# A change to a kernel

A Trainium2 kernel in raw Bass. Each change is traced through the code before it is run; then its result is given, and at the end why.

## The inputs

From the reference program:

~~~python
kernel_name = 'mk_seq_preln_d1_jaxref_r8_167e5a'
~~~

The reference program's inputs, by name, type and shape:

~~~text
L0_attn_x: float32 [2, 1024, 128]
L0_attn_Wq: float32 [128, 128]
L0_attn_bq: float32 [128]
L0_attn_Wk: float32 [128, 128]
L0_attn_bk: float32 [128]
L0_attn_Wv: float32 [128, 128]
L0_attn_bv: float32 [128]
L0_attn_Wo: float32 [128, 128]
L0_attn_bo: float32 [128]
L0_attn_rel_emb: float32 [32, 16]
L0_ffn_router_w: float32 [8, 128]
L0_ffn_router_b: float32 [8]
L0_ffn_w1: float32 [8, 128, 512]
L0_ffn_b1: float32 [8, 512]
L0_ffn_w2: float32 [8, 512, 128]
L0_ffn_b2: float32 [8, 128]
L0_ffn_gamma: float32 [128]
L0_ffn_beta: float32 [128]
~~~

## The kernel

This version passes the check below. Parts that the changes do not touch are left out, as marked.

~~~python
from contextlib import ExitStack
import numpy as np
import concourse.bass as bass
from concourse import mybir
F32 = mybir.dt.float32
BF16 = mybir.dt.bfloat16
FP16 = mybir.dt.float16
ALU = mybir.AluOpType
ACT = mybir.ActivationFunctionType
AX = mybir.AxisListType
B, N, D, H, HD = 2, 1024, 128, 16, 8
F = 512
NBUCKET, MAXDIST = 32, 128
SCALE = float(HD) ** -0.5
EPS = 1e-5
TILES = B * N // 128
TPB = N // 128
HG = 4
GPB = H // HG
# ... lines 20 to 27 stand in the diff
BSC = 64.0
LSC = 2048.0
# ... lines 30 to 35 stand in the diff
def step_cols(ic, jb):
    off = max(0, jb * 128 - ic * IC)
# ... lines 38 to 58 left out
NSM = 3
SPLIT = {SPLIT0: 0, NU - 2: 1}
assert NU % NSM == 0
NEAR0, NEAR1 = 176, 240
def near_cols(ic, jb):
    i0 = ic * IC + step_cols(ic, jb)[0]
# ... lines 65 to 76 left out
def places():
    pts, t = [], 0.0
    for s in range(NSTEP):
        ic, jb = STEPS[(s + 1) % NSTEP]
        half = 2 * step_cols(ic, jb)[1] + (640 if near_cols(ic, jb) else 0)
# ... lines 82 to 85 left out
    out, own, done = {}, {}, 0.0
    for u in range(NU):
        at = t * (S_START + (S_END - S_START) * done / sum(costs[:-1]))
        if u == NU - 1:
            at = t * M1_AT
        done += costs[u]
        s, pos = next((s, pos) for c, s, pos in pts if c > at % t)
        (own if at >= t else out).setdefault((s, pos), []).append(u)
# ... lines 94 to 104 stand in the diff
    for u in range(OWN0 + 2, NU - 1):
        own.setdefault(slots[(u - OWN0 - 2) * len(slots) // (NU - 3 - OWN0)], []).append(u)
    own[slots[-1]].append(NU - 1)
# ... lines 108 to 122 left out
LAST_BANK = BANKS2[-1]
# ... lines 124 to 136 left out
def build(nc, x, early, late, vectors, table, out):
    ctx = ExitStack()
    with ctx:
        def sb(name, shape, dt=F32):
            return ctx.enter_context(nc.sbuf_tensor(name, shape, dt))
        def sem(name):
            return ctx.enter_context(nc.semaphore(name))
        X = sb("X", [128, TILES, D])
        XN = sb("XN", [128, TILES, D])
        xnT = sb("xnT", [128, B, N])
        QS = sb("QS", [128, B, 2, NPART, N], BF16)
# ... lines 148 to 153 stand in the diff
        VG = sb("VG", [128, 2, TPB, HG, 2 * HD])
        PT = sb("PT", [128, 3, HG, IC])
        OT = sb("OT", [128, G, N])
        FM = sb("FM", [128, TPB, HG, 3])
        NM = sb("NM", [128, 2, 16])
# ... lines 159 to 183 stand in the diff
        rs = sb("rs", [128, TILES])
        U = sb("U", [128, 2, IC])
        Z = sb("Z", [128, 2, IC])
        mhalf = sb("mhalf", [128, 4])
        work = QS[:, :, :, :, :].rearrange("p b q a n -> p (b q a n)").bitcast(F32)
        X1 = work[:, 4 * IC:8 * IC].rearrange("p (t d) -> p t d", d=D)
        T2 = [work[:, 8 * IC:9 * IC], work[:, 9 * IC:10 * IC]] + [
            OT[:, 0:1, c * IC:(c + 1) * IC].rearrange("p o n -> p (o n)") for c in range(2)]
# ... lines 192 to 209 stand in the diff
        s_var = sem("s_var")
        s_sd = sem("s_sd")
        s_xn = sem("s_xn")
# ... lines 213 to 233 stand in the diff
        s_smr = sem("s_smr")
        s_smf = sem("s_smf")
        s_dm = sem("s_dm")
        s_ms = sem("s_ms")
        s_md = [sem(f"s_md{i}") for i in range(2)]
# ... lines 239 to 254 left out
        e_v3 = sem("e_v3"); e_r3 = sem("e_r3")
        e_sc = sem("e_sc")
# ... lines 257 to 304 stand in the diff
                for h in range(HG):
                    r0 = 32 * hg + HD * h
                    sp.dma_start(DEN[r0:r0 + HD, b, c0:c1], OT[32 * h + HD:32 * h + 2 * HD, g, c0:c1]).then_inc(done, 16)
# ... lines 308 to 344 stand in the diff
                move_m(1 - p, 0, g + 1)
                sp.wait_ge(s_str, 2 * NSTEP * g + 2 * (FIRST_STEP[1] + 4))
                load_half(g + 2, p, 0)
                for k in sums[1:]:
# ... lines 349 to 360 stand in the diff
            gather_all(5)
            move_m(1, 1, G - 1)
            gather_all(6)
            for c in range(2):
                sp.wait_ge(s_ov, 2 + 2 * (G - 1) + c + 1)
                gather(G - 1, c * IC, (c + 1) * IC, s_g[2 + c])
            ov = out.rearrange("b (t p) d -> p (b t) d", p=128)
            for c in range(4):
                sp.wait_ge(e_u, c + 1)
                sp.dma_start(ov[:, 4 * c:4 * c + 4, :],
                             U[:, c % 2, :].rearrange("p (t d) -> p t d", t=4)).then_inc(e_out[c % 2], 16)
            sp.wait_ge(e_out[0], 32)
# ... lines 373 to 386 stand in the diff
                                      VA[:, bass.ds(g, 1), :, :].rearrange("p o t (h d) -> p (o t) h d", d=HD)
# ... lines 388 to 412 stand in the diff
            pool.wait_ge(s_xn, 4)
            for t in range(TILES):
                nc.gpsimd.tensor_tensor(X[:, t, :], X[:, t, :], rows[:, 1, :], ALU.add).then_inc(s_xb, 1)
            pool.wait_ge(s_v, 4)
            for r in range(0, G // 2 - 1):
                for p in range(2):
# ... lines 419 to 424 stand in the diff
                np2[0] += 1
                ins.then_inc(s_p2, 1)
                pool.wait_ge(s_p2, np2[0])
            def rstd(c, dst, ready, done, n):
# ... lines 429 to 431 left out
                nc.gpsimd.tensor_tensor(dst[:, 4 * c:4 * c + 4], v, mhalf[:, :], ALU.pow).then_inc(done, 1)
            def add_rows(c):
                pool.wait_ge(e_pe["t"], c + 1)
                t = T2[c].rearrange("p (t d) -> p t d", d=D)
                nc.gpsimd.tensor_tensor(t, t, rows[:, 4:5, :].broadcast_to([128, 4, D]), ALU.add).then_inc(e_tb, 1)
                x1 = X1[:, 4 * c:4 * c + 4, :]
                nc.gpsimd.tensor_tensor(x1, x1, rows[:, 3:4, :].broadcast_to([128, 4, D]), ALU.add).then_inc(e_xb, 1)
# ... lines 439 to 448 left out
            add_rows(3)
            rstd(2, rs, e_v3, e_r3, 3)
# ... lines 451 to 495 stand in the diff
                    act.wait_ge(s_str, 2 * NSTEP * g + 2 * s + q + 1)
                    if q == 0:
                        act.wait_ge(s_pv, NSTEP * g + s + 1)
                    nc.scalar.activation(PT[:, s % 3, 2 * q:2 * q + 2, off:off + w],
                                         ST[:, q, :, off:off + w], ACT.Exp).then_inc(s_exp, 1)
            def sums(g, ic):
                act.wait_ge(s_pv, NSTEP * g + 3 + (NSTEP if ic else FIRST_STEP[1]))
# ... lines 503 to 516 left out
            def task(n):
                kind, c = TASKS2[n]
                bank = ps[:, BANKS2[n], :]
                if kind == "t":
                    act.wait_ge(e_pe["t"], c + 1)
                    nc.scalar.copy(tT[:, c % 2, :], bank).then_inc(e_tTs, 1)
                elif kind[0] == "h":
                    f = int(kind[1])
# ... lines 525 to 531 stand in the diff
                    group(2 * r + p)
            group(G - 2)
# ... lines 534 to 537 left out
        def _(dve):
            n0 = [0]
            def own(ins):
# ... lines 541 to 604 stand in the diff
                wait_apart(dve, s_smr, NU * g + k + 1)
                if u[0] == "m":
                    half = u[1]
                    nc.vector.tensor_copy(mrow[:, half, :], bank.bitcast(BF16)[0:8, 0:IC]).then_inc(s_smf, 1)
                    return
                ib, heads = u[1], u[2]
                if u[0] == "far":
                    w, piece = u[4], u[5]
                    nc.vector.tensor_reduce(FM[:, ib, heads[0]:heads[-1] + 1, piece],
                                            bank[:, 0:w * len(heads)].rearrange("p (h n) -> p h n", n=w),
                                            AX.X, ALU.max).then_inc(s_smf, 1)
# ... lines 616 to 623 left out
                if k in SPLIT:
                    half = SPLIT[k]
# ... lines 626 to 630 left out
                    nc.vector.tensor_reduce(nm, fm, AX.X, ALU.max, negate=True).then_inc(s_dm, 1)
# ... lines 632 to 635 left out
                    nc.vector.tensor_tensor(m1, nm3, m0, ALU.subtract).then_inc(s_ms, 1)
            def units(g, p, with_reciprocals=False):
                dve.wait_ge(s_nb, g)
                for k in range(NU - 1):
                    unit(g, p, k)
                    if with_reciprocals and k in RECIP_AFTER:
                        i = RECIP_AFTER.index(k)
                        if i == 0:
# ... lines 644 to 650 stand in the diff
                unit(0, 0, k, direct=True)
            for r in range(0, G // 2 - 1):
# ... lines 653 to 664 left out
            def invert(c, part, parts):
                w = IC // parts
                if c >= 2:
                    dve.wait_ge(s_g[1], 128 * (GPB - 1))
# ... lines 669 to 671 left out
            def normalise(c):
# ... lines 673 to 675 left out
                nc.vector.tensor_tensor(num, num, DEN[:, c // 2, (c % 2) * IC:(c % 2 + 1) * IC],
                                        ALU.mult).then_inc(e_at, 1)
# ... lines 678 to 684 left out
            def residual(c):
                dve.wait_ge(e_pe["y"], c + 1)
                nc.vector.tensor_tensor(X1[:, 4 * c:4 * c + 4, :].rearrange("p t d -> p (t d)"),
                                        ps[:, BANKS2[TASKS2.index(("y", c))], :],
                                        X[:, 4 * c:4 * c + 4, :].rearrange("p t d -> p (t d)"), ALU.add).then_inc(e_x1, 1)
# ... lines 690 to 698 left out
            def ffn_sum(c):
                got = (ps[:, LAST_BANK:LAST_BANK + 4, 0:128] if c == 3 else
# ... lines 701 to 703 left out
                nc.vector.tensor_tensor(Z[:, c % 2, :].rearrange("p (t d) -> p t d", d=D), got,
                                        T2[c].rearrange("p (t d) -> p t d", d=D),
                                        ALU.add).then_inc(e_z, 1)
# ... lines 707 to 751 left out
            ffn_sum(3)
            scaled(3)
# ... lines 754 to 762 stand in the diff
                    last = nc.tensor.transpose(ps[:, BANK["T", b, half], i * 128:(i + 1) * 128],
                                               XN[:, b * TPB + 4 * half + i, :], idf[:, :])
                last.then_inc(s_tp, 1)
            def task_qk(b, c, qk):
                pe.wait_ge(s_xt, 2 * b + c + 1)
                nc.tensor.matmul(ps[:, BANK["QK"[qk], b, c], :], (wq_s, wk_s)[qk][:, :],
                                 xnT[:, b, c * IC:(c + 1) * IC], start=True, stop=True).then_inc(s_tp, 1)
            def task_v(b, half):
                for i in range(4):
                    j0 = (4 * half + i) * 128
                    last = nc.tensor.matmul(ps[:, BANK["V", b, half], i * 128:(i + 1) * 128],
                                            xnT[:, b, j0:j0 + 128], wv_s[:, :], start=True, stop=True)
                last.then_inc(s_tp, 1)
            def task_qks(b, c):
# ... lines 777 to 804 stand in the diff
                u = UNITS[k]
                bank = SM[:, k % NSM, :]
                pe.wait_ge(s_smf, NU * g + k + 1)
                if u[0] == "m":
                    half = u[1]
                    pe.wait_ge(s_ms, 2 * g + half + 1)
# ... lines 811 to 827 left out
            def scores(g, p, s, q):
                ic, jb = STEPS[s]
# ... lines 830 to 836 stand in the diff
                                            KA[0:KST, p, jb // 4, h, (jb % 4) * 128:(jb % 4 + 1) * 128],
                                            QA[0:KST, p, ic, h, off:off + w], start=True, stop=not near,
# ... lines 839 to 841 left out
            def biases(p, s):
                ic, jb = STEPS[s]
                off, w = step_cols(ic, jb)
                near = near_cols(ic, jb)
                for q in range(2 if near else 0):
                    for h in range(2 * q, 2 * q + 2):
                        for c, u0, n in near:
                            for e in range(2):
                                r0 = 64 * c + 32 * e
                                last = nc.tensor.matmul(ST[r0:r0 + 32, q, h % 2, off:off + n], flb[:, 32 * e:32 * e + 32],
                                                        TT[:, p, h, u0:u0 + n], start=False, stop=True,
                                                        skip_group_check=True)
                    last.then_inc(s_str, 1)
            def values(g, p, s):
                ic, jb = STEPS[s]
                off, w = step_cols(ic, jb)
                if jb == 0:
                    pe.wait_ge(s_ov, 2 * g + ic + 2)
# ... lines 860 to 865 left out
            def task(n):
                kind, c = TASKS2[n]
                bank = ps[:, BANKS2[n], :]
                if n == 0:
                    pe.wait_ge(s_late, 16)
                    pe.wait_ge(s_smf, NSM + NU * G)
                if BANKS2[n] >= 6 and n < len(WITHIN) + 8:
                    pe.wait_ge(s_ov, 2 + 2 * G)
# ... lines 874 to 893 left out
                else:
# ... lines 895 to 899 left out
                    order = ([(f, i) for f in range(4) for i in range(4)] if c == 3 else
# ... lines 901 to 906 left out
                last.then_inc(e_pe[kind[0]], 1)
            def group(g, p, load, last=False, first=False):
                def s_units_at(s, pos):
                    for k in (OWN_UNITS0 if first else OWN_UNITS).get((s, pos), []):
                        unit(g, p, k)
# ... lines 912 to 918 stand in the diff
                        at = (g, p, s + 1)
# ... lines 920 to 926 stand in the diff
                    if at:
                        scores(*at, 1)
# ... lines 929 to 934 left out
                    s_units_at(s, 2)
                    if last:
# ... lines 937 to 967 stand in the diff
                for p in range(2):
                    group(2 * r + p, p, r + 1 + p)
            group(G - 2, 0, G // 2)
            group(G - 1, 1, 0, last=True)
            for n in range(len(WITHIN), len(TASKS2)):
                if n == len(WITHIN):
                    pe.wait_ge(s_exp, 2 + 2 * NSTEP * G)
                task(n)
# ... lines 976 to 995 stand in the diff
    large = exact + (np.log(np.maximum(n, 1).astype(np.float32) / np.float32(exact))
                     / np.float32(np.log(MAXDIST / exact)) * np.float32(NBUCKET - exact)).astype(np.int32)
    return np.where(n < exact, np.maximum(n, 0), np.minimum(large, NBUCKET - 1))
def _constants():
    n = np.arange(BW) - 127
    oh = np.zeros((NBUCKET, BW), np.float32)
# ... lines 1002 to 1021 stand in the diff
    import numpy as _np
    import concourse.bacc as _bacc
    from concourse import mybir as _mybir
    from concourse.bass_utils import run_bass_kernel_spmd as _run
    onehot, mask, flip = _constants()
    col = lambda v: _np.asarray(v).reshape(-1, D).T
    order = _np.arange(D).reshape(GPB, HG, HD).transpose(0, 2, 1).reshape(-1)
# ... lines 1029 to 1043 stand in the diff
    ins, feed = {}, {}
    for k, a in arrays.items():
        ins[k] = nc.dram_tensor("in_" + k, a.shape, _mybir.dt.from_np(a.dtype), kind="ExternalInput").ap()
# ... lines 1047 to 1051 left out
~~~

## The check

Each version is built for the chip and then run in the instruction-level simulator with its race detector on. The run must end, and the outputs must be finite and agree with the reference within bounds. A version can fail by a data race, a semaphore race, a deadlock, NaN or inf, wrong values, a read of memory that it has not written, or a refusal by the build. The simulator fills memory that was never written with NaN and refuses most reads of bytes that still belong to an earlier tile.

## Change 1, to the kernel above

~~~diff
--- before.py
+++ after.py
@@ -20,8 +20,8 @@
 G = B * GPB
 NPART = 3
 ROWS = NPART * NPART * HD
-KS = 96
-MROW = 96
+KS = ROWS
+MROW = ROWS
 KST = MROW + 2
 IC = 512
 NEG = -1.0e30
@@ -30,6 +30,7 @@
 MASK16 = -60000.0
 BW = 384
 NEARU = 240
+XC = BW // 128
 STEPS = [(ic, jb) for ic in range(N // IC) for jb in range(4 * (ic + 1))]
 NSTEP = len(STEPS)
 FIRST_STEP = {ic: STEPS.index((ic, 0)) for ic in range(N // IC)}
@@ -94,11 +95,11 @@
     return out, own
 S_START, S_END, M1_AT = 0.15, 1.03, 1.06
 NEXT_UNITS, OWN_UNITS = places()
-QK_AT = {3: (0, 0), 5: (0, 1), 8: (1, 0), 10: (1, 1)}
-REMAINDER_AT = {6: (0, 0), 8: (0, 1), 11: (1, 0), 13: (1, 1)}
-FLIP_AT = {14: 2, 15: 3, 16: 4, 18: 5, 19: 6, 20: 7}
+QK_AT = {1: (0, 0), 3: (0, 1), 5: (1, 0), 7: (1, 1)}
+REMAINDER_AT = {4: (0, 0), 6: (0, 1), 8: (1, 0), 10: (1, 1)}
+V_AT = {9: 0, 11: 1}
 RECIP_AFTER = (6, 14, 22, 30)
-OWN0 = 25
+OWN0 = 17
 def places0():
     own, out = {}, {}
     slots = [(s, pos) for s in range(FIRST_STEP[1] - 1) for pos in range(3)]
@@ -148,6 +149,7 @@
         QA = sb("QA", [128, 2, 2, HG, IC], BF16)
         KA = sb("KA", [128, 2, 2, HG, IC], BF16)
         TT = sb("TT", [128, 2, HG, NEARU], FP16)
+        TL = sb("TL", [128, NEARU, H], FP16)
         NB = sb("NB", [128, 2, HG, 256], BF16)
         NBH = sb("NBH", [128, H, 256], BF16)
         VA = sb("VA", [128, G, TPB, HG * HD])
@@ -159,25 +161,26 @@
         MC = sb("MC", [128, 2, 4, 2, HG], BF16)
         mrow = sb("mrow", [8, 2, IC], BF16)
         junk = sb("junk", [128, NSM, HG, 256], BF16)
+        eps = sb("eps", [128, 1])
         idb = sb("idb", [128, 128], BF16)
         flb = sb("flb", [128, 64 + 128], BF16)
         warm = sb("warm", [128, 1])
         tmp4 = sb("tmp4", [128, TILES])
-        early_s = sb("early_s", [128, 5 * D + 64 + 8])
+        early_s = sb("early_s", [128, 5 * D + 64 + 8 + 2 * XC])
         wq_s, wk_s, wv_s, idf = (early_s[:, i * D:(i + 1) * D] for i in range(4))
         flp = early_s[:, 4 * D:5 * D + 64]
         cols = early_s[:, 5 * D + 64:5 * D + 72]
+        mk_s = early_s[:, 5 * D + 72:5 * D + 72 + 2 * XC].rearrange("p (a c o) -> p a c o", a=2, o=1)
         late_s = sb("late_s", [128, D + 2 * F])
         wo_s, w1_s = late_s[:, 0:D], late_s[:, D:D + F]
         w2_s = late_s[:, D + F:D + 2 * F].rearrange("p (t d) -> p t d", d=D)
         rows = sb("rows", [128, 5, D])
-        table_s = sb("table_s", [NBUCKET, H + 4 * BW])
+        table_s = sb("table_s", [NBUCKET, H + 2 * BW])
         emb_s = table_s[:, 0:H]
         oh_s = table_s[:, H:H + 2 * BW].rearrange("p (a x) -> p a x", a=2)
-        mk_s = table_s[0:H, H + 2 * BW:H + 4 * BW].rearrange("p (a x) -> p a x", a=2)
-        Ff = sb("Ff", [H, BW])
-        F16 = sb("F16", [H, 2, BW], FP16)
-        Fr = sb("Fr", [H, BW], BF16)
+        Ff = sb("Ff", [128, XC, H])
+        F16 = sb("F16", [128, 2, XC, H], FP16)
+        Fr = sb("Fr", [128, XC, H], BF16)
         st6 = sb("st6", [128, TILES, 6])
         mv = sb("mv", [128, TILES, 2])
         sd = sb("sd", [128, TILES])
@@ -192,18 +195,21 @@
         tT = work[:, 10 * IC:12 * IC].rearrange("p (c n) -> p c n", c=2)
         hid = [work[:, 0:4 * IC],
                KA[:, 0:1, :, :, :].rearrange("p o c h n -> p (o c h n)").bitcast(F32)]
-        R = PT[:, 1:3, :, :]
-        rev = PT[:, 0, :, :].rearrange("p h n -> p (h n)").bitcast(BF16).rearrange("p (h c) -> p h c", c=256)
+        R = [PT[:, 1, :, :], OT[:, 4:6, :].rearrange("p g (c n) -> p (g c) n", n=IC)]
+        rev = PT[:, 0, :, :].rearrange("p h n -> p (h n)").bitcast(BF16)
         NUM, DEN = XN, xnT
         ps = ctx.enter_context(nc.psum_tensor("ps", [128, 8, 512], F32))
         ST = ps[:, 0:4, :].rearrange("p (b h) n -> p b h n", b=2)
         SM = ps[:, 4:4 + NSM, :]
         OV = ps[:, 7, :]
         qk_d = nc.dram_tensor("qk_scratch", (2, 2, NPART * G, HG * HD, IC), BF16, kind="Internal")
-        f16_d = nc.dram_tensor("f16_scratch", (H, 2, BW), FP16, kind="Internal")
-        fr_d = nc.dram_tensor("fr_scratch", (H, BW), BF16, kind="Internal")
-        s_x = [sem(f"s_x{b}") for b in range(B)]
-        s_w = sem("s_w")
+        f16_d = nc.dram_tensor("f16_scratch", (2, BW, H), FP16, kind="Internal")
+        fr_d = nc.dram_tensor("fr_scratch", (BW, H), BF16, kind="Internal")
+        s_x = [sem(f"s_x{k}") for k in range(2 * B)]
+        s_tab = sem("s_tab")
+        s_early = sem("s_early")
+        s_rows = sem("s_rows")
+        s_eps = sem("s_eps")
         s_zero = sem("s_zero")
         s_cst = sem("s_cst")
         s_d0 = sem("s_d0")
@@ -213,21 +219,23 @@
         s_tp = sem("s_tp")
         s_xt = sem("s_xt")
         s_q1 = sem("s_q1")
-        s_q3 = [sem(f"s_q3{b}") for b in range(B)]
+        s_q3 = [[sem(f"s_q3{b}{x}") for x in "qk"] for b in range(B)]
+        s_mid = sem("s_mid")
         s_r = sem("s_r")
         s_p0 = sem("s_p0")
         s_vc = sem("s_vc")
         s_v = sem("s_v")
         s_f = sem("s_f")
         s_fst = [sem(f"s_fst{i}") for i in range(2)]
-        s_rev = [sem(f"s_rev{i}") for i in range(2)]
+        s_rev = sem("s_rev")
+        s_tl = sem("s_tl")
+        s_tt = sem("s_tt")
         s_flip = sem("s_flip")
         s_nbh = sem("s_nbh")
         s_qst = [[sem(f"s_qst{b}{c}") for c in range(2)] for b in range(B)]
         s_late = sem("s_late")
         s_xb = sem("s_xb")
         s_ldqk = [[sem(f"s_ldqk{p}{i}") for i in range(2)] for p in range(2)]
-        s_ldt = [sem(f"s_ldt{p}") for p in range(2)]
         s_warm = sem("s_warm")
         s_nb = sem("s_nb")
         s_vg = sem("s_vg")
@@ -257,48 +265,33 @@
         e_u = sem("e_u")
         s_p2 = sem("s_p2")
         e_out = [sem(f"e_out{i}") for i in range(2)]
-        NW = 3
         block = ctx.enter_context(nc.Block())
         @block.sync
         def _(sp):
             xv = x.rearrange("b (t p) d -> p (b t) d", p=128)
-            for b in range(B):
-                sp.dma_start(X[:, b * TPB:(b + 1) * TPB, :], xv[:, b * TPB:(b + 1) * TPB, :]).then_inc(s_x[b], 16)
-                if b == 0:
-                    for dst, src in [(table_s[:, :], table), (early_s[:, :], early),
-                                     (rows[:, :, :], bass.AP(vectors.tensor, 0, [[0, 128], [D, 5], [1, D]]))]:
-                        sp.dma_start(dst, src).then_inc(s_w, 16)
+            for k in range(2 * B):
+                sp.dma_start(X[:, 4 * k:4 * k + 4, :], xv[:, 4 * k:4 * k + 4, :]).then_inc(s_x[k], 16)
+                if k == 1:
+                    sp.dma_start(rows[:, :, :], bass.AP(vectors.tensor, 0, [[0, 128], [D, 5], [1, D]])).then_inc(s_rows, 16)
             sp.dma_start(late_s[:, :], late).then_inc(s_late, 16)
             GN = HG * HD * IC
-            QN, CN = 2 * NPART * G * GN, NPART * G * GN
-            def store_q(b, c):
-                sp.wait_ge(s_q3[b], c * 2 + 1)
-                sp.dma_start(bass.AP(qk_d, c * CN + b * GPB * GN, [[IC, 128], [G * GN, NPART], [1, IC]]),
-                             QS[:, b, 0, :, c * IC:(c + 1) * IC]).then_inc(s_qst[b][c], 16)
-            def store_k(b, c):
-                sp.wait_ge(s_q3[b], c * 2 + 2)
-                for a in range(NPART):
-                    sp.dma_start(bass.AP(qk_d, QN + c * CN + (b * GPB * NPART + a) * GN,
-                                         [[NPART * GN, GPB], [IC, HG * HD], [1, IC]]),
-                                 QS[:, b, 1, a, c * IC:(c + 1) * IC]).then_inc(s_qst[b][c], 16)
+            PN = G * GN
+            def store(b, c, qk):
+                sp.wait_ge(s_q3[b][qk], c + 1)
+                sp.dma_start(bass.AP(qk_d, (2 * c + qk) * NPART * PN + b * GPB * GN, [[IC, 128], [PN, NPART], [1, IC]]),
+                             QS[:, b, qk, :, c * IC:(c + 1) * IC]).then_inc(s_qst[b][c], 16)
             def load_half(g, p, c):
-                rows_q = [[0, NPART], [HG * IC, HD], [1, HG * IC]]
-                rows_k = [[0, NPART], [HG * IC, NPART * HD], [1, HG * IC]]
-                for a in range(NPART):
-                    sp.dma_start(QA[24 * a:24 * a + 24, p, c, :, :].rearrange("r h n -> r (h n)"),
-                                 bass.AP(qk_d, g * GN + (c * CN + a * G * GN), rows_q)).then_inc(s_ldqk[p][c], 16)
-                sp.dma_start(KA[0:ROWS, p, c, :, :].rearrange("r h n -> r (h n)"),
-                             bass.AP(qk_d, g * (NPART * GN) + (QN + c * CN), rows_k)).then_inc(s_ldqk[p][c], 16)
-            def load_tt(hg, p):
-                for part in range(2):
-                    sp.dma_start(TT[64 * part:64 * part + 64, p, :, :],
-                                 bass.AP(f16_d, hg * (HG * 2 * BW) + part * BW, [[1, 64], [2 * BW, HG], [1, NEARU]])
-                                 ).then_inc(s_ldt[p], 16)
+                at = g * GN + 2 * c * NPART * PN
+                rows_q = [[HG * IC, HD], [PN, NPART], [1, HG * IC]]
+                rows_k = [[HG * IC, HD], [0, NPART], [1, HG * IC]]
+                for u in range(NPART):
+                    r0 = u * NPART * HD
+                    for tile, start, pattern in ((QA, at, rows_q), (KA, at + (NPART + u) * PN, rows_k)):
+                        sp.dma_start(tile[r0:r0 + NPART * HD, p, c, :, :].rearrange("r h n -> r (h n)"),
+                                     bass.AP(qk_d, start, pattern)).then_inc(s_ldqk[p][c], 16)
             def move_m(p, half, g):
                 wait_apart(sp, s_smf, NU * g + (NU - 1 if half else UNITS.index(("m", 0))) + NSM + 1)
-                for part in range(2):
-                    sp.dma_start(QA[MROW + part:MROW + part + 1, p, half, :, :],
-                                 mrow[4 * part:4 * part + 4, half, :]).then_inc(s_md[half], 16)
+                sp.dma_start(QA[MROW:MROW + 2, p, half, :, :], mrow[:, half, :]).then_inc(s_md[half], 16)
             def gather(g, c0, c1, done):
                 b, hg = g // GPB, g % GPB
                 num = NUM[:, b * TPB:(b + 1) * TPB, :].rearrange("p t d -> p (t d)")
@@ -308,37 +301,39 @@
                 for h in range(HG):
                     r0 = 32 * hg + HD * h
                     sp.dma_start(num[r0:r0 + HD, c0:c1], OT[32 * h:32 * h + HD, g, c0:c1]).then_inc(done, 16)
-            store_q(0, 0)
             sp.wait_ge(s_f, 1)
-            sp.dma_start(fr_d.ap(), Fr[:, :]).then_inc(s_fst[0], 16)
-            store_k(0, 0)
+            sp.dma_start(bass.AP(fr_d, 0, [[H, 128], [128 * H, XC], [1, H]]), Fr[:, :, :]).then_inc(s_fst[0], 16)
+            sp.wait_ge(s_f, 2)
+            for part in range(2):
+                sp.dma_start(bass.AP(f16_d, part * BW * H, [[H, 128], [128 * H, XC], [1, H]]),
+                             F16[:, part, :, :]).then_inc(s_fst[1], 16)
             sp.wait_ge(s_fst[0], 16)
-            sp.dma_start(rev[:, 0:HG, :], bass.AP(fr_d, 0, [[1, 128], [BW, HG], [1, 256]])).then_inc(s_rev[0], 16)
-            sp.wait_ge(s_f, 2)
-            sp.dma_start(f16_d.ap(), F16[:, :, :]).then_inc(s_fst[1], 16)
-            sp.wait_ge(s_zero, 5)
-            sp.wait_ge(s_qst[0][0], 64)
+            sp.dma_start(rev[:, :], bass.AP(fr_d, 0, [[H, 128], [1, 256 * H]])).then_inc(s_rev, 16)
+            store(0, 0, 0)
+            store(0, 0, 1)
+            sp.wait_ge(s_fst[1], 32)
+            sp.wait_ge(s_zero, 1)
+            sp.wait_ge(s_qst[0][0], 32)
             load_half(0, 0, 0)
-            store_q(0, 1)
-            store_k(0, 1)
-            sp.dma_start(rev[:, HG:H, :], bass.AP(fr_d, HG * BW, [[1, 128], [BW, H - HG], [1, 256]])).then_inc(s_rev[1], 16)
-            sp.wait_ge(s_qst[0][1], 64)
+            for part in range(2):
+                sp.dma_start(TL[64 * part:64 * part + 64, :, :].rearrange("r u h -> r (u h)"),
+                             bass.AP(f16_d, part * BW * H, [[H, 64], [1, NEARU * H]])).then_inc(s_tl, 16)
+            store(0, 1, 0)
+            store(0, 1, 1)
+            sp.wait_ge(s_qst[0][1], 32)
             load_half(0, 0, 1)
-            sp.wait_ge(s_fst[1], 16)
-            load_tt(0, 0)
             load_half(1, 1, 0)
             load_half(1, 1, 1)
-            load_tt(1, 1)
             move_m(0, 0, 0)
             for c in range(2):
-                store_q(1, c)
-                store_k(1, c)
+                for qk in range(2):
+                    store(1, c, qk)
             for c in range(2):
-                sp.wait_ge(s_qst[1][c], 64)
+                sp.wait_ge(s_qst[1][c], 32)
             def gather_all(g):
                 sp.wait_ge(s_ov, 2 + 2 * (g + 1))
                 gather(g, 0, N, s_g[g // GPB])
-            def load(g, hg, p, sums=()):
+            def load(g, p, sums=()):
                 move_m(p, 1, g)
                 for k in sums[:1]:
                     gather_all(k)
@@ -349,12 +344,11 @@
                     gather_all(k)
                 wait_apart(sp, s_str, 2 * NSTEP * g + 2 * NSTEP)
                 load_half(g + 2, p, 1)
-                load_tt(hg, p)
             for r in range(0, G // 2 - 2):
                 for p in range(2):
-                    load(2 * r + p, (2 * r + 2) % GPB + p, p)
-            load(G - 4, 2, 0, sums=(0, 1))
-            load(G - 3, 3, 1, sums=(2, 3))
+                    load(2 * r + p, p)
+            load(G - 4, 0, sums=(0, 1))
+            load(G - 3, 1, sums=(2, 3))
             move_m(0, 1, G - 2)
             gather_all(4)
             move_m(1, 0, G - 1)
@@ -373,14 +367,9 @@
             sp.wait_ge(e_out[1], 32)
         @block.gpsimd
         def _(pool):
-            for pad in (QA, KA):
-                nc.gpsimd.memset(pad[64:96, :, :, :, :].rearrange("p q c h n -> p (q c h n)").bitcast(F32),
-                                 0.0).then_inc(s_zero, 1)
-            pool.wait_ge(s_zero, 2)
-            nc.gpsimd.memset(KA[96:98, :, :, :, :], 1.0).then_inc(s_zero, 1)
-            pool.wait_ge(s_zero, 3)
+            nc.gpsimd.memset(KA[64:KST, :, :, :, :].rearrange("p q c h n -> p (q c h n)"), 1.0).then_inc(s_zero, 1)
+            pool.wait_ge(s_zero, 1)
             nc.gpsimd.memset(VG[:, :, :, :, :], 1.0).then_inc(s_zero, 1)
-            nc.gpsimd.memset(junk[:, :, :, :], 0.0).then_inc(s_zero, 1)
             nc.gpsimd.memset(mhalf[:, :], -0.5).then_inc(s_p2, 1)
             def copy_v(g, p):
                 nc.gpsimd.tensor_copy(VG[:, p, :, :, 0:HD],
@@ -388,25 +377,35 @@
                                       ).then_inc(s_vg, 1)
             def copy_nb(hg, p):
                 nc.gpsimd.tensor_copy(NB[:, p, :, :], NBH[:, bass.ds(HG * hg, HG), :]).then_inc(s_nb, 1)
+            def copy_tt(hg, p):
+                nc.gpsimd.tensor_copy(TT[:, p, :, :].rearrange("p h u -> p u h"),
+                                      TL[:, :, bass.ds(HG * hg, HG)]).then_inc(s_tt, 1)
             def add_bv(b):
                 for half in range(2):
                     pool.wait_ge(s_vc, 2 * b + half + 1)
                     v = VA[:, b * GPB:(b + 1) * GPB, 4 * half:4 * half + 4, :]
                     bv = rows[:, 0, :].rearrange("p (g o r) -> p g o r", g=GPB, o=1)
                     nc.gpsimd.tensor_tensor(v, v, bv.broadcast_to([128, GPB, 4, HG * HD]), ALU.add).then_inc(s_v, 1)
-            pool.wait_ge(s_zero, 5)
-            pool.wait_ge(s_w, 16 * NW)
+            for c in range(2):
+                pool.wait_ge(s_mid, 2 * c + 1)
+                q = QS[:, 0, 0, :, c * IC:(c + 1) * IC]
+                nc.gpsimd.tensor_tensor(q[:, 2, :], R[0][:, 2 * c, :], q[:, 1, :], ALU.subtract).then_inc(s_q3[0][0], 1)
+            pool.wait_ge(s_zero, 2)
+            pool.wait_ge(s_rows, 16)
             add_bv(0)
             pool.wait_ge(s_v, 2)
             copy_v(0, 0)
             copy_v(1, 1)
+            pool.wait_ge(s_tl, 32)
+            copy_tt(0, 0)
+            copy_tt(1, 1)
             for k in range(4):
                 c, qk = k // 2, k % 2
                 q = QS[:, 1, qk, :, c * IC:(c + 1) * IC]
                 pool.wait_ge(s_r, k + 1)
-                nc.gpsimd.tensor_copy(q[:, 1, :], R[:, 1, k, :]).then_inc(s_p0, 1)
+                nc.gpsimd.tensor_copy(q[:, 1, :], R[1][:, k, :]).then_inc(s_p0, 1)
                 pool.wait_ge(s_p0, k + 1)
-                nc.gpsimd.tensor_tensor(q[:, 2, :], R[:, 1, k, :], q[:, 1, :], ALU.subtract).then_inc(s_q3[1], 1)
+                nc.gpsimd.tensor_tensor(q[:, 2, :], R[1][:, k, :], q[:, 1, :], ALU.subtract).then_inc(s_q3[1][qk], 1)
             add_bv(1)
             pool.wait_ge(s_nbh, 8)
             copy_nb(1, 1)
@@ -419,6 +418,7 @@
                     g = 2 * r + p
                     pool.wait_ge(s_pv, NSTEP * g + NSTEP + 3)
                     copy_nb((2 * r + 2) % GPB + p, p)
+                    copy_tt((2 * r + 2) % GPB + p, p)
                     copy_v(g + 2, p)
             np2 = [1]
             def own(ins):
@@ -451,45 +451,53 @@
             rstd(3, rs, e_v3, e_r3, 4)
         @block.scalar
         def _(act):
-            act.wait_ge(s_w, 16 * NW)
-            nc.scalar.activation(warm[:, :], cols[:, 3:4], ACT.Sqrt).then_inc(s_warm, 1)
-            def turned(b):
-                for half in range(2):
-                    act.wait_ge(s_tp, TASK["T", b, half] + 1)
-                    nc.scalar.copy(xnT[:, b, half * IC:(half + 1) * IC], ps[:, BANK["T", b, half], :]).then_inc(s_xt, 1)
-            def first_parts(b):
-                for c in range(2):
-                    for qk in range(2):
-                        act.wait_ge(s_tp, TASK["QK"[qk], b, c] + 1)
-                        nc.scalar.activation(QS[:, b, qk, 0, c * IC:(c + 1) * IC], ps[:, BANK["QK"[qk], b, c], :],
-                                             ACT.Identity, bias=cols[:, qk:qk + 1]).then_inc(s_q1, 1)
+            act.dma_start(table_s[:, :], table).then_inc(s_tab, 16)
+            act.dma_start(early_s[:, :], early).then_inc(s_early, 16)
+            act.wait_ge(s_eps, 1)
+            nc.scalar.activation(warm[:, :], eps[:, :], ACT.Sqrt).then_inc(s_warm, 1)
+            def turned(b, half):
+                act.wait_ge(s_tp, TASK["T", b, half] + 1)
+                nc.scalar.copy(xnT[:, b, half * IC:(half + 1) * IC], ps[:, BANK["T", b, half], :]).then_inc(s_xt, 1)
+            def first_parts(b, c):
+                for qk in range(2):
+                    act.wait_ge(s_tp, TASK["QK"[qk], b, c] + 1)
+                    nc.scalar.activation(QS[:, b, qk, 0, c * IC:(c + 1) * IC], ps[:, BANK["QK"[qk], b, c], :],
+                                         ACT.Identity, bias=cols[:, qk:qk + 1]).then_inc(s_q1, 1)
             def copy_v(b):
                 for half in range(2):
                     act.wait_ge(s_tp, TASK["V", b, half] + 1)
                     nc.scalar.copy(VA[:, b * GPB:(b + 1) * GPB, 4 * half:4 * half + 4, :].rearrange("p g t r -> p t g r"),
                                    ps[:, BANK["V", b, half], :].rearrange("p (t g r) -> p t g r", t=4, g=GPB)
                                    ).then_inc(s_vc, 1)
-            def copy_nbh(i0, i1):
-                for i in range(i0, i1):
-                    act.wait_ge(s_flip, i + 1)
-                    nc.scalar.copy(NBH[:, 2 * i:2 * i + 2, :],
-                                   ps[:, FLIP_BANK[i], :].rearrange("p (h c) -> p h c", c=256)).then_inc(s_nbh, 1)
-            def deviation(b):
-                act.wait_ge(s_var, b + 1)
-                nc.scalar.activation(sd[:, b * TPB:(b + 1) * TPB], mv[:, b * TPB:(b + 1) * TPB, 1], ACT.Sqrt,
-                                     bias=cols[:, 3:4]).then_inc(s_sd, 1)
+            def copy_nbh(i):
+                act.wait_ge(s_flip, i + 1)
+                nc.scalar.copy(NBH[:, :, 32 * i:32 * i + 32],
+                               ps[:, FLIP_BANK[i], :].rearrange("p (c h) -> p h c", h=H)).then_inc(s_nbh, 1)
+            def deviation(k):
+                act.wait_ge(s_var, k + 1)
+                nc.scalar.activation(sd[:, 4 * k:4 * k + 4], mv[:, 4 * k:4 * k + 4, 1], ACT.Sqrt,
+                                     bias=eps[:, :]).then_inc(s_sd, 1)
             deviation(0)
-            turned(0)
+            turned(0, 0)
             deviation(1)
-            first_parts(0)
+            act.wait_ge(s_early, 16)
+            first_parts(0, 0)
+            turned(0, 1)
+            first_parts(0, 1)
             copy_v(0)
-            copy_nbh(0, 2)
-            turned(1)
-            first_parts(1)
+            for i in range(4):
+                copy_nbh(i)
+            deviation(2)
+            deviation(3)
+            for i in range(4, 8):
+                copy_nbh(i)
+            turned(1, 0)
+            turned(1, 1)
+            first_parts(1, 0)
+            first_parts(1, 1)
             copy_v(1)
-            copy_nbh(2, 8)
             act.wait_ge(s_warm, 1)
-            nc.scalar.activation(warm[:, :], cols[:, 3:4], ACT.Exp).then_inc(s_warm, 1)
+            nc.scalar.activation(warm[:, :], eps[:, :], ACT.Exp).then_inc(s_warm, 1)
             def exps(g, s):
                 off, w = step_cols(*STEPS[s])
                 for q in range(2):
@@ -525,7 +533,6 @@
                     act.wait_ge(e_pe["h"], h_count(n))
                     nc.scalar.activation(hid[c % 2][:, f * IC:(f + 1) * IC], bank, ACT.Relu,
                                          bias=cols[:, 4 + f:5 + f]).then_inc(e_hs, 1)
-            act.wait_ge(s_q3[1], 4)
             exps(0, 0)
             for r in range(0, G // 2 - 1):
                 for p in range(2):
@@ -541,64 +548,70 @@
                 n0[0] += 1
                 ins.then_inc(s_d0, 1)
                 dve.wait_ge(s_d0, n0[0])
+            nc.vector.memset(eps[:, :], EPS).then_inc(s_eps, 1)
             nc.vector.memset(OV[:, :], 0.0).then_inc(s_ov, 2)
             nc.vector.memset(FM[:, :, :, :], NEG).then_inc(s_smf, NSM)
             nc.vector.memset(st6[:, :, :], 0.0).then_inc(s_exp, 2)
             dve.wait_ge(s_exp, 2)
-            def stats0(b):
-                t0, t1 = b * TPB, (b + 1) * TPB
-                dve.wait_ge(s_x[b], 16)
-                for t in range(t0, t1):
+            def stats0(k):
+                dve.wait_ge(s_x[k], 16)
+                for t in range(4 * k, 4 * k + 4):
                     last = nc.vector.bn_stats(st6[:, t, :], X[:, t, :])
                 own(last)
-                for t in range(t0, t1):
+                for t in range(4 * k, 4 * k + 4):
                     last = nc.vector.bn_aggr(mv[:, t, :], st6[:, t, :])
                 last.then_inc(s_var, 1)
-            def norm(b):
-                t0, t1 = b * TPB, (b + 1) * TPB
-                dve.wait_ge(s_sd, b + 1)
-                own(nc.vector.reciprocal(rs[:, t0:t1], sd[:, t0:t1]))
-                for t in range(t0, t1):
+            def norm(k):
+                dve.wait_ge(s_sd, k + 1)
+                own(nc.vector.reciprocal(rs[:, 4 * k:4 * k + 4], sd[:, 4 * k:4 * k + 4]))
+                for t in range(4 * k, 4 * k + 4):
                     last = nc.vector.tensor_scalar(XN[:, t, :], X[:, t, :], mv[:, t, 0:1], rs[:, t:t + 1],
                                                    ALU.subtract, ALU.mult)
-                    if t % 4 == 3:
-                        last.then_inc(s_xn, 1)
-            def split(b, c, qk):
-                k = b * 4 + c * 2 + qk
+                last.then_inc(s_xn, 1)
+            def split(c, qk):
+                k = c * 2 + qk
                 dve.wait_ge(s_q1, k + 1)
-                bank = ps[:, BANK["QK"[qk], b, c], :]
-                q = QS[:, b, qk, :, c * IC:(c + 1) * IC]
-                R_ = R[:, 0, k, :]
+                bank = ps[:, BANK["QK"[qk], 0, c], :]
+                q = QS[:, 0, qk, :, c * IC:(c + 1) * IC]
+                R_ = R[0][:, k, :]
                 own(nc.vector.scalar_tensor_tensor(R_, bank, cols[:, qk:qk + 1], q[:, 0, :],
                                                    ALU.add, ALU.subtract))
-                own(nc.vector.tensor_copy(q[:, 1, :], R_))
-                nc.vector.tensor_tensor(q[:, 2, :], R_, q[:, 1, :], ALU.subtract).then_inc(s_q3[0], 1)
+                mid = nc.vector.tensor_copy(q[:, 1, :], R_).then_inc(s_mid, 1)
+                if qk:
+                    dve.wait_ge(s_mid, k + 1)
+                    nc.vector.tensor_tensor(q[:, 2, :], R_, q[:, 1, :], ALU.subtract).then_inc(s_q3[0][1], 1)
+            def bias_table():
+                got = ps[:, BANK["F", 0, 0], 0:2 * XC * H].rearrange("p (a c h) -> p a c h", a=2, c=XC)
+                mask = [mk_s[:, a, :, :].broadcast_to([128, XC, H]) for a in range(2)]
+                dve.wait_ge(s_tp, TASK["F", 0, 0] + 1)
+                nc.vector.scalar_tensor_tensor(Fr[:, :, :], got[:, 1, :, :], SCALE, mask[1],
+                                               ALU.mult, ALU.add).then_inc(s_f, 1)
+                own(nc.vector.scalar_tensor_tensor(Ff[:, :, :], got[:, 0, :, :], SCALE / BSC, mask[0],
+                                                   ALU.mult, ALU.add))
+                own(nc.vector.tensor_copy(F16[:, 0, :, :], Ff[:, :, :]))
+                own(nc.vector.tensor_tensor(Ff[:, :, :], Ff[:, :, :], F16[:, 0, :, :], ALU.subtract))
+                nc.vector.tensor_scalar(F16[:, 1, :, :], Ff[:, :, :], LSC, None, ALU.mult).then_inc(s_f, 1)
             def remainder(c, qk):
                 k = 2 * c + qk
                 dve.wait_ge(s_q1, 4 + k + 1)
-                nc.vector.scalar_tensor_tensor(R[:, 1, k, :], ps[:, BANK["QK"[qk], 1, c], :], cols[:, qk:qk + 1],
+                nc.vector.scalar_tensor_tensor(R[1][:, k, :], ps[:, BANK["QK"[qk], 1, c], :], cols[:, qk:qk + 1],
                                                QS[:, 1, qk, 0, c * IC:(c + 1) * IC],
                                                ALU.add, ALU.subtract).then_inc(s_r, 1)
             stats0(0)
             norm(0)
+            dve.wait_ge(s_early, 16)
+            bias_table()
             stats0(1)
-            dve.wait_ge(s_w, 16 * NW)
+            norm(1)
             nc.vector.tensor_copy(idb[:, :], idf[:, :]).then_inc(s_cst, 1)
             nc.vector.tensor_copy(flb[:, :], flp[:, :]).then_inc(s_cst, 1)
-            split(0, 0, 0)
-            dve.wait_ge(s_tp, TASK["F", 0, 1] + 1)
-            nc.vector.scalar_tensor_tensor(Fr[:, :], ps[0:H, BANK["F", 0, 1], 0:BW], SCALE,
-                                           mk_s[:, 1, :], ALU.mult, ALU.add).then_inc(s_f, 1)
-            split(0, 0, 1)
-            own(nc.vector.scalar_tensor_tensor(Ff[:, :], ps[0:H, BANK["F", 0, 0], 0:BW], SCALE / BSC,
-                                               mk_s[:, 0, :], ALU.mult, ALU.add))
-            own(nc.vector.tensor_copy(F16[:, 0, :], Ff[:, :]))
-            own(nc.vector.tensor_tensor(Ff[:, :], Ff[:, :], F16[:, 0, :], ALU.subtract))
-            nc.vector.tensor_scalar(F16[:, 1, :], Ff[:, :], LSC, None, ALU.mult).then_inc(s_f, 1)
-            for qk in range(2):
-                split(0, 1, qk)
-            norm(1)
-            dve.wait_ge(s_zero, 5)
+            for c in range(2):
+                for qk in range(2):
+                    split(c, qk)
+            for k in range(2, 4):
+                stats0(k)
+            for k in range(2, 4):
+                norm(k)
             def unit(g, p, k, direct=False):
                 u = UNITS[k]
                 bank = SM[:, k % NSM, :]
@@ -644,7 +657,7 @@
                             dve.wait_ge(s_g[0], 128 * GPB)
                         den = DEN[:, 0, 128 * i:128 * i + 128]
                         nc.vector.reciprocal(den, den).then_inc(s_rc, 1)
-            dve.wait_ge(s_nbh, 2)
+            dve.wait_ge(s_nbh, 8)
             for k in range(NU - 1):
                 if k in REMAINDER_AT:
                     remainder(*REMAINDER_AT[k])
@@ -754,9 +767,12 @@
             finish(3)
         @block.tensor
         def _(pe):
-            def task_f(i):
-                nc.tensor.matmul(ps[0:H, BANK["F", 0, i], 0:BW], emb_s[:, :], oh_s[:, i, :],
-                                 start=True, stop=True).then_inc(s_tp, 1)
+            def task_f():
+                for k in range(2 * XC):
+                    last = nc.tensor.matmul(ps[:, BANK["F", 0, 0], k * H:(k + 1) * H],
+                                            oh_s[:, k // XC, (k % XC) * 128:(k % XC + 1) * 128], emb_s[:, :],
+                                            start=True, stop=True)
+                last.then_inc(s_tp, 1)
             def task_t(b, half):
                 pe.wait_ge(s_xn, 2 * b + half + 1)
                 for i in range(4):
@@ -777,28 +793,26 @@
                 for qk in range(2):
                     task_qk(b, c, qk)
             def task_flip(i):
-                pe.wait_ge(s_rev[i >= 2], 16)
                 if i >= 2:
                     pe.wait_ge(s_nbh, i - 1)
-                if FLIP_BANK[i] == 2:
-                    pe.wait_ge(s_r, 4)
-                nc.tensor.matmul(ps[:, FLIP_BANK[i], :], flb[:, 64:192], rev[:, 2 * i:2 * i + 2, :],
+                nc.tensor.matmul(ps[:, FLIP_BANK[i], :], flb[:, 64:192], rev[:, 512 * i:512 * i + 512],
                                  start=True, stop=True).then_inc(s_flip, 1)
-            pe.wait_ge(s_w, 16 * NW)
+            pe.wait_ge(s_tab, 16)
+            task_f()
+            pe.wait_ge(s_early, 16)
             task_t(0, 0)
+            task_qks(0, 0)
             task_t(0, 1)
-            task_qks(0, 0)
-            task_f(0)
-            task_f(1)
             task_qks(0, 1)
             task_v(0, 0)
             task_v(0, 1)
             pe.wait_ge(s_f, 2)
             pe.wait_ge(s_ov, 2)
             pe.wait_ge(s_cst, 2)
-            task_flip(0)
-            task_flip(1)
-            pe.wait_ge(s_q3[0], 2)
+            pe.wait_ge(s_rev, 16)
+            for i in range(8):
+                task_flip(i)
+            pe.wait_ge(s_q3[0][1], 1)
             task_t(1, 0)
             task_t(1, 1)
             def unit(g, p, k):
@@ -830,7 +844,7 @@
                 off, w = step_cols(ic, jb)
                 near = near_cols(ic, jb)
                 if q == 0 and jb == 0:
-                    pe.wait_ge(s_md[ic], 32 * g + 32)
+                    pe.wait_ge(s_md[ic], 16 * g + 16)
                 pe.wait_ge(s_exp, 2 * NSTEP * g + 2 * s + q + 1)
                 for h in range(2 * q, 2 * q + 2):
                     last = nc.tensor.matmul(ST[:, q, h % 2, off:off + w],
@@ -912,7 +926,7 @@
                     if not last:
                         for k in (NEXT_UNITS0 if first else NEXT_UNITS).get((s, pos), []):
                             if k in HALF_UNITS:
-                                pe.wait_ge(s_ldqk[1 - p][HALF_UNITS[k]], 64 * load)
+                                pe.wait_ge(s_ldqk[1 - p][HALF_UNITS[k]], 96 * load)
                             unit(g + 1, 1 - p, k)
                 for s in range(NSTEP):
                     if s + 1 < NSTEP:
@@ -920,7 +934,7 @@
                     else:
                         at = None if last else (g + 1, 1 - p, 0)
                         if not last:
-                            pe.wait_ge(s_ldt[1 - p], 32 * load)
+                            pe.wait_ge(s_tt, g + 2)
                     if at:
                         scores(*at, 0)
                     s_units_at(s, 0)
@@ -937,31 +951,27 @@
                         for n in tasks_at(s):
                             task(n)
             HALF_UNITS = {0: 0, min(k for k, u in enumerate(UNITS) if u[0] != "m" and u[1] >= 4): 1}
-            pe.wait_ge(s_q3[0], 4)
-            pe.wait_ge(s_nbh, 2)
+            pe.wait_ge(s_q3[0][1], 2)
+            pe.wait_ge(s_nbh, 8)
             for k in range(OWN0):
                 if k in QK_AT:
                     if k == min(QK_AT):
                         pe.wait_ge(s_vc, 2)
                     task_qk(1, *QK_AT[k])
-                if k in (12, 13):
-                    if k == 12:
+                if k in V_AT:
+                    if k == min(V_AT):
                         pe.wait_ge(s_r, 2)
-                    task_v(1, k - 12)
-                if k in FLIP_AT:
-                    task_flip(FLIP_AT[k])
+                    task_v(1, V_AT[k])
                 if k in HALF_UNITS:
-                    pe.wait_ge(s_ldqk[0][HALF_UNITS[k]], 64)
+                    pe.wait_ge(s_ldqk[0][HALF_UNITS[k]], 96)
                 unit(0, 0, k)
             pe.wait_ge(s_r, 4)
             pe.wait_ge(s_vc, 4)
-            pe.wait_ge(s_nbh, 8)
             nc.tensor.matmul(ps[0:64, 0, 0:64], flb[:, 0:64], flb[:, 0:64], start=True, stop=True).then_inc(s_pv, 3)
-            pe.wait_ge(s_ldt[0], 32)
+            pe.wait_ge(s_tt, 1)
             for q in range(2):
                 scores(0, 0, 0, q)
                 unit(0, 0, OWN0 + q)
-            biases(0, 0)
             group(0, 0, 1, first=True)
             group(1, 1, 2)
             for r in range(1, G // 2 - 1):
@@ -976,20 +986,19 @@
 def h_count(n):
     return sum(k[0] == "h" for k, _ in TASKS2[:n + 1])
 def stage0_tasks():
-    order = []
-    for b in range(B):
-        order += [("T", b, 0), ("T", b, 1), ("Q", b, 0), ("K", b, 0)]
-        if b == 0:
-            order += [("F", 0, 0), ("F", 0, 1)]
-        order += [("Q", b, 1), ("K", b, 1), ("V", b, 0), ("V", b, 1)]
-    bank = {("F", 0, 0): 6, ("F", 0, 1): 7}
+    order = [("F", 0, 0)]
+    for half in range(2):
+        order += [("T", 0, half), ("Q", 0, half), ("K", 0, half)]
+    order += [("V", 0, 0), ("V", 0, 1)]
+    order += [("T", 1, 0), ("T", 1, 1), ("Q", 1, 0), ("K", 1, 0), ("Q", 1, 1), ("K", 1, 1), ("V", 1, 0), ("V", 1, 1)]
+    bank = {("F", 0, 0): 6}
     bank.update({("T", 0, 0): 0, ("T", 0, 1): 1, ("Q", 0, 0): 2, ("K", 0, 0): 3, ("Q", 0, 1): 4,
                  ("K", 0, 1): 5, ("V", 0, 0): 0, ("V", 0, 1): 1,
                  ("T", 1, 0): 2, ("T", 1, 1): 3, ("Q", 1, 0): 0, ("K", 1, 0): 1, ("Q", 1, 1): 2,
                  ("K", 1, 1): 3, ("V", 1, 0): 0, ("V", 1, 1): 1})
     return {t: n for n, t in enumerate(order)}, bank
 TASK, BANK = stage0_tasks()
-FLIP_BANK = [6, 7, 2, 7, 2, 7, 2, 7]
+FLIP_BANK = [6 + i % 2 for i in range(8)]
 def _bucket(n):
     n = np.asarray(n)
     exact = NBUCKET // 2
@@ -1002,20 +1011,20 @@
     ok = n >= 0
     oh[_bucket(n[ok]), np.nonzero(ok)[0]] += 1.0
     oh[NBUCKET - 1, ok] -= 1.0
-    mask_hi = np.repeat(np.where(ok, 0.0, MASK16)[None].astype(np.float32), H, 0)
+    mask_hi = np.where(ok, 0.0, MASK16).astype(np.float32)
     m = np.arange(BW)
     nr = 255 - m
     okr = nr >= 0
     ohr = np.zeros((NBUCKET, BW), np.float32)
     ohr[_bucket(nr[okr]), np.nonzero(okr)[0]] += 1.0
     ohr[NBUCKET - 1, okr] -= 1.0
-    mask_rev = np.repeat(np.where(okr, 0.0, NEG)[None].astype(np.float32), H, 0)
+    mask_rev = np.where(okr, 0.0, NEG).astype(np.float32)
     flip = np.zeros((128, 64), np.float32)
     for r in range(64):
         flip[r, 63 - r] = BSC
         flip[64 + r, 63 - r] = BSC / LSC
     flip = np.concatenate([flip, np.eye(128, dtype=np.float32)[::-1]], 1)
-    return np.stack([oh, ohr], 1), np.stack([mask_hi, mask_rev], 1), flip
+    return np.stack([oh, ohr], 1), np.stack([mask_hi, mask_rev]).reshape(2 * XC, 128).T, flip
 def kernel(L0_attn_x, L0_attn_Wq, L0_attn_bq, L0_attn_Wk, L0_attn_bk, L0_attn_Wv, L0_attn_bv, L0_attn_Wo,
            L0_attn_bo, L0_attn_rel_emb, L0_ffn_router_w, L0_ffn_router_b, L0_ffn_w1, L0_ffn_b1, L0_ffn_w2,
            L0_ffn_b2, L0_ffn_gamma, L0_ffn_beta):
@@ -1029,15 +1038,14 @@
     early = _np.concatenate([_np.asarray(L0_attn_Wq)[order].T, _np.asarray(L0_attn_Wk)[order].T, _np.asarray(L0_attn_Wv).T,
                              _np.eye(D, dtype=_np.float32), flip, col(_np.asarray(L0_attn_bq)[order]), col(_np.asarray(L0_attn_bk)[order]),
                              col(_np.asarray(L0_ffn_b2)[0]), _np.full((D, 1), EPS, _np.float32),
-                             col(_np.asarray(L0_ffn_b1)[0])], axis=1)
+                             col(_np.asarray(L0_ffn_b1)[0]), mask], axis=1)
     w2 = _np.asarray(L0_ffn_w2)[0].reshape(F // 128, 128, D).transpose(1, 0, 2).reshape(128, F)
     late = _np.concatenate([_np.asarray(L0_attn_Wo).T, _np.asarray(L0_ffn_w1)[0], w2], axis=1)
     vectors = _np.stack([_np.asarray(v) for v in (L0_attn_bv, L0_attn_bo, L0_ffn_gamma, L0_ffn_beta,
                                                 _np.asarray(L0_ffn_b2)[0])])
-    table = _np.zeros((NBUCKET, H + 4 * BW), _np.float32)
+    table = _np.zeros((NBUCKET, H + 2 * BW), _np.float32)
     table[:, 0:H] = L0_attn_rel_emb
     table[:, H:H + 2 * BW] = onehot.reshape(NBUCKET, -1)
-    table[0:H, H + 2 * BW:] = mask.reshape(H, -1)
     arrays = {"x": L0_attn_x, "early": early, "late": late, "vectors": vectors, "table": table}
     arrays = {k: _np.ascontiguousarray(v) for k, v in arrays.items()}
     nc = _bacc.Bacc("TRN2", target_bir_lowering=False, num_devices=1)
~~~

### Trace

1. Hunks in order.
 - KS and MROW go from 96 to ROWS = 72, so KST = 74. XC = 3 is new.
 - QK_AT, REMAINDER_AT, V_AT and OWN0 = 17 are new; FLIP_AT goes.
 - TL and eps are new. early_s grows by the masks, table_s shrinks, and Ff, F16 and Fr are transposed.
 - R becomes a list: R[0] in PT slot 1, R[1] in OT groups 4 and 5. rev is flat in PT slot 0.
 - DRAM scratch layouts change. s_x is split in four; s_tab, s_early, s_rows, s_eps, s_mid, s_tl and s_tt are new; s_q3 is indexed by qk.
 - SP: new store, load_half, move_m, rev and TL loads; load_tt goes.
 - Pool: one KA memset, no QA or junk memset, copy_tt, and the third part of q for batch 0.
 - ACT: issues two loads, new order, and the wait on s_q3[1] goes.
 - DVE: stats per quarter, bias_table, split of batch 0.
 - PE: one F task in bank 6, eight flips in banks 6 and 7, counts 16*g+16 and 96*load, s_tt, and the call `biases(0, 0)` goes.
 - Task order, host masks and table follow.

2. Rows of QA and KA. For u, `rows_q` gives row 24u+3d+a = part a of dimension d, and `rows_k` gives part u of dimension d. All nine products occur over 72 rows. The store offset `(2 * c + qk) * NPART * PN + b * GPB * GN` matches the load's `g * GN + 2 * c * NPART * PN`, with K at `(NPART + u) * PN` past it. DMAs per half: 3 × 2 × 16 = 96, equal to `96 * load`. Stores: two per (b, c), 32. The memset covers KA[64:74] with 1.0; rows 64 to 71 are overwritten after SP's `wait_ge(s_zero, 1)`, rows 72 and 73 stay 1. QA rows 72 and 73 come from mrow. Nothing from 74 on enters a KST-row matmul. Closed.

3. Is space exceeded? TL adds 7680 bytes and the masks and eps 28. table_s saves 3072, Ff 1344, F16 1344, Fr 672. Net growth is 1276 bytes. Summing the printed large buffers gives about 203 KB in decimal thousands, against about 208 KiB. Not close enough to fail on this change.

4. Start-up banks. F is in bank 6, read by bias_table; PE waits `s_f, 2` before flips. DVE's memset of bank 7 is closed by `s_ov, 2`. Flip i waits s_nbh >= i-1, so copy i-2 has left the same bank. T(0,0) leaves bank 0 before V(0,0), because task_qks waited for s_xt. T(1,0) and T(1,1) take banks 2 and 3 after `wait_ge(s_q3[0][1], 1)`: that increment follows split(0,0)'s own wait and split(0,1)'s reads. Banks 4 to 6 wait for `s_q3[0][1], 2` and `s_nbh, 8`. The s_tp order F,T,Q,K,T,Q,K,V,V equals the PE order. Closed.

5. Batch 1 within the 17 units. PE k=1,3,5,7 computes Q/K into banks 0 to 3; the first waits `s_vc, 2`, and s_xt >= 4 frees banks 2 and 3 for c=1. DVE remainders sit at k=4,6,8,10. PE k=9 waits s_r >= 2, reached before DVE's unit 6; PE's unit 8 needs only s_smf >= 9, so six units of DVE work are allowed by then. No cycle. V goes to banks 0 and 1, whose last readers were remainder(0,0) and (0,1). Closed.

6. Start-up waits for a cycle. SP waits s_f 1 and 2, then loads rev with no dependence on flips. Flips wait s_rev. ACT runs copy_nbh(0..3), deviation(2) and (3), then copies 4 to 7. DVE reaches stats0(2) after four splits, which need s_q1 = 4, made before any NBH copy. No cycle. Pool waits s_mid 1 and 3, then s_rows, s_vc, s_tl. SP's TL load needs load_half(0,0,0) with the waits ahead of it, and s_fst[1] = 32. Closed.

7. Aliases. rev in PT slot 0 is last read by flip 7; ACT's copy_nbh(7) waits for it before exps. R[0] in PT slot 1 is last read by the q and k third parts. Their stores and loads precede PE's scores through s_q3, s_qst and s_ldqk, and ACT follows through s_str. R[1] is in OT, so dropping `act.wait_ge(s_q3[1], 4)` leaves PT unaffected; groups 4 and 5 of OT are written only after scores on operands that came from those third parts. Closed.

8. TT. copy_tt increments s_tt once per group in order; group g waits `s_tt, g + 2` before group g+1's first scores, and PE waits `s_tt, 1` before group 0. TL row r reads up to index 63+239 = 302 of 384. Overwrites wait for `s_pv, NSTEP * g + NSTEP + 3`. Closed.

9. junk loses its memset. Its uses are in left-out lines, so no finding rests on it.

10. Does anything still do the near-bias work of group 0, step 0? The sequence is now `scores(0, 0, 0, q)`, `unit(0, 0, OWN0 + q)` for q = 0, 1, then `group(0, 0, 1, first=True)`. scores uses `stop=not near`: for a near step the accumulation stays open. biases adds `TT` with `start=False, stop=True` and, per q, `last.then_inc(s_str, 1)`. (0, 0) is a diagonal step, where near columns must exist (the body of near_cols is left out). The two increments of s_str for that step are then those of biases: ACT counts exactly `2 * NSTEP * g + 2 * s + q + 1`, two per step, so scores cannot also give them for a near step without the count drifting in the passing code. The guard in scores is left out, but this count fixes it.

11. Could group issue the missing biases itself? From `def group` to `scores(*at, 1)` the body is printed through the context and hunk. For s = 0 it sets at = (0, 0, 1) and calls `scores(*at, 0)` with no biases call first. That call runs `pe.wait_ge(s_exp, 2 * NSTEP * g + 2 * s + q + 1)` = 3. s_exp stands at 2 from the st6 memset. The third increment is exps(0, 0) with q = 0, and ACT there waits s_str >= 1, which nobody has raised. Any biases call in the left-out later lines of group comes after this blocked wait on the same PE queue.

12. The cycle: PE waits for s_exp 3, ACT waits for s_str 1, and only PE raises s_str. DVE, Pool and SP then stop on PE's products. It holds on every schedule. Had scores incremented regardless, the result would instead be scores without diagonal bias and mask, thus wrong values; the s_str count argues against that.

13. Weighing: the start-up rework closes in steps 2 to 8. The removed `biases(0, 0)` leaves the first step of group 0 without its completion increments, so the forecast is a hang at the start of the first group, with wrong values as the distant alternative.

Verdict before the run: it deadlocks (chance of passing: 3 in 100).

### Result

The version deadlocked.

~~~text
DeadlockException: Deadlock detected!
simulate(): machine quiescent with 64 timeline(s) still parked — deadlock:
  core 0 I-116: parked on SemWait { wait: SyncWait { sync_type: semaphore, id: 148, ant_name: Some("s_smf"), wait_mode: sem_ge_imm, wait_value: Some(42), wait_reg: None }, receive_overhead_ns: 0 }
  core 0 I-1241: parked on SemWait { wait: SyncWait { sync_type: semaphore, id: 147, ant_name: Some("s_smr"), wait_mode: sem_ge_imm, wait_value: Some(20), wait_reg: None }, receive_overhead_ns: 7 }
  core 0 I-2402: parked on SemWait { wait: SyncWait { sync_type: semaphore, id: 154, ant_name: Some("s_exp"), wait_mode: sem_ge_imm, wait_value: Some(3), wait_reg: None }, receive_overhead_ns: 29 }
[cut]
~~~

## Trying a fix

Steps 10 to 12 found it: I-2402, waiting for `s_exp` 3, is PE's `scores(*at, 0)` for step 1, parked because the call `biases(0, 0)` was removed. The wait on `s_smr` for 20 is DVE's unit 19, starved behind it. The call must return before `group(0, 0, 1, first=True)`.

~~~diff
--- before.py
+++ after.py
@@ -973,4 +973,5 @@
                 scores(0, 0, 0, q)
                 unit(0, 0, OWN0 + q)
+            biases(0, 0)
             group(0, 0, 1, first=True)
             group(1, 1, 2)
~~~

The call closes both score halves of step 0 and raises `s_str` twice, so ACT's two exponentials can take `s_exp` from 2 to 4 and PE can pass its wait for 3. `TT` slot 0 is covered by the wait `s_tt, 1`, and no tile or semaphore is added. The remaining risk is a fault later than this point that the hang hid, such as a left-out use of `junk` or of the 72-row layout; the printed counts agree, so passing is likely. Chance of passing: 88 in 100.

The patched version passed the check.

The pass confirms that the one missing call was the whole fault that the check could see, and that the hang hid no later fault that the check can see; the patched version was not run on a chip. The patch cures it: the call brings back bias work and increments together, and adds no wait beyond the earlier version's. It gives up no part of the rework, and the printed code shows no second place to mend.

## Why change 1 failed

The deciding rule comes from the code: a counted wait needs its increments, and PE, their only source for a near step, is blocked behind its own wait. Before the change, the call ahead of `group` supplied them for the first step.

These are hardware semaphore waits, and the Trainium skill page on hangs lists an unsatisfiable set of waits as a cause, so a chip would hang too; not run there.

The trace in hindsight. The cause and the cycle were both right. Steps 10 to 12 decided it.

The sum in step 3 holds for the large buffers, those of about 2.5 KB and more per partition: 202872 bytes. All the printed buffers together come to 207408 bytes, still below about 208 KiB. The growth of 1276 bytes recounts correctly.

Step 10 rested on left-out bodies, the guard in `scores` and `near_cols`; the hang supports its inference and sets aside the wrong-values alternative of step 12. Step 9 left `junk` open on left-out lines, and step 3 summed only the large buffers; the patched version keeps both as they are and passes, so neither fails the check. No second fault was named, and none showed.

To carry over. When a start-up sequence of a software pipeline is rewritten, check that the first step still gets every call the loop issues one step ahead, above all a call that carries the completion increments another engine counts.
